# A change to a kernel

A Trainium2 kernel in raw Bass. Each change is traced through the code before it is run; then its result is given, and at the end why.

## The inputs

From the reference program:

~~~python
kernel_name = 'mk_adj_resnorm_d4_adj_r2_2a14a9'
~~~

The reference program's inputs, by name, type and shape:

~~~text
x: float32 [16, 512, 64]
adj: float32 [16, 512, 512]
nodemask: bool [16, 512]
L0_gnn_W1: float32 [64, 128]
L0_gnn_b1: float32 [128]
L0_gnn_W2: float32 [128, 64]
L0_gnn_b2: float32 [64]
L1_gnn_kernel: float32 [64, 64]
L2_gnn_gamma: float32 [64]
L2_gnn_beta: float32 [64]
L2_gnn_W: float32 [64, 64]
L2_gnn_b: float32 [64]
L3_gnn_W1: float32 [64, 64]
L3_gnn_b1: float32 [64]
L3_gnn_W2: float32 [64, 64]
L3_gnn_b2: float32 [64]
L3_gnn_W_ih: float32 [192, 64]
L3_gnn_b_ih: float32 [192]
L3_gnn_W_hh: float32 [192, 64]
L3_gnn_b_hh: float32 [192]
~~~

## The kernel

This version passes the check below. Parts that the changes do not touch are left out, as marked.

~~~python
from contextlib import ExitStack
import concourse.bass as bass
from concourse import mybir
ALU = mybir.AluOpType
ACT = mybir.ActivationFunctionType
DT = mybir.dt
F32, F16, BF16, U16, I16, I32, U8 = DT.float32, DT.float16, DT.bfloat16, DT.uint16, DT.int16, DT.int32, DT.uint8
B, N, C, H = 16, 512, 64, 128
P = 128
NT = N // P
PAIRS = B // 2
G = 16
# ... lines 13 to 15 left out
K = 6
# ... lines 17 to 20 left out
CW = 8
GROUPS = C // 8
STEEP = 64.0
TAUS = 3
# ... lines 25 to 41 stand in the diff
    for name, n, dt in FIELDS:
        views[name] = t[:, at:at + n] if dt == F32 else t[:, at:at + n].bitcast(dt)
# ... lines 44 to 67 left out
def wait(eng, sem, value):
    if not isinstance(value, int) or value > 0:
        eng.wait_ge(sem, value)
def hold(eng, sem, value, passed):
    eng.wait_ge(sem, value)
# ... lines 73 to 78 stand in the diff
    with ctx:
        def sb(name, shape, dt):
            return ctx.enter_context(nc.sbuf_tensor(name, shape, dt))
        def sem(name):
# ... lines 83 to 88 stand in the diff
        identb = sb("identb", [P, P], BF16)
        identh = sb("identh", [P, P], F16)
# ... lines 91 to 95 left out
        w0a_s = sb("w0a_s", [2 * C, H], F32)
        b0a_s = sb("b0a_s", [H, 1], F32)
        w0b_s = sb("w0b_s", [H, C], F32)
# ... lines 99 to 104 stand in the diff
        b2_s = sb("b2_s", [C + 1, C], F32)
        w3a_s = sb("w3a_s", [C, C], F32)
# ... lines 107 to 110 left out
        with ExitStack() as bank_ctx:
            ring_pair = bank_ctx.enter_context(nc.psum_tensor("ring", [P, 2, 512], F32))
            bcast = bank_ctx.enter_context(nc.psum_tensor("bcast", [P, 3, 512], F32))
            rows = [bank_ctx.enter_context(nc.psum_tensor(f"rows{i}", [P, 512], F32)) for i in range(2)]
            found_bank = bank_ctx.enter_context(nc.psum_tensor("found_bank", [P, 512], F32))
        ring = [ring_pair[:, i, :] for i in range(2)]
        nb_sum = nv_sum = ring[1][:, 0:NT]
        dense_bank = bcast[:, 2, :]
# ... lines 119 to 121 left out
        with sort_ctx:
            def ss(name, shape, dt):
                return sort_ctx.enter_context(nc.sbuf_tensor(name, shape, dt))
            keys = [ss(f"keys{n}", [P, PAIRS, N], F32) for n in range(2)]
            parts = ss("parts", [P, 3, PAIRS, N], BF16)
            steps, size = [], 0
# ... lines 128 to 133 left out
            delta = ss("delta", [P, PAIRS * N // 2], F16)
# ... lines 135 to 137 left out
            place = ss("place", [P, N], F32)
# ... lines 139 to 141 left out
            made_of = fields(stage[:, 0:CONSTS])
            at_i = stage[:, 4096:4104].bitcast(I32)
# ... lines 144 to 158 stand in the diff
        late = sb("late", [P, 4, G * C], U16)
        change, first = late[:, 0:3, :], late[:, 3, :].bitcast(BF16)
# ... lines 161 to 167 stand in the diff
        drop1, kept_t = adj_b, neigh_t
        small = sb("small", [P, 16, NT], F32)
        small_u = sb("small_u", [P, 4, NT], U16)
# ... lines 171 to 181 left out
        cnt2 = sb("cnt2", [P, 2, G * C], F16)
        words = sb("words", [P, 3, G * C], U16)
        own = words[:, 0, :].bitcast(BF16).rearrange("p (g c) -> p g c", g=G)
        sizes = words[:, 0, 0:(G - 1) * C].bitcast(F16)
        picked = sb("picked", [P, 4, TAUS, G * C], U16)
        result = sb("result", [P, 4, NT, TAUS, C], U16)
        pool12 = picked[:, :, :, :].rearrange("p w k n -> p (w k n)")
        idx_at, temps_at = 0, 3 * NT * K * C
# ... lines 190 to 200 stand in the diff
        feat_t = sum_t[0:C, :]
        pre = sb("pre", [P, NT, C], F32)
# ... lines 203 to 208 left out
        sb = outer
# ... lines 210 to 230 left out
        inv_root = sb("inv_root", [P, B, NT], F32)
        last_mom = sb("last_mom", [P, 2, B, NT], F32)
# ... lines 233 to 247 stand in the diff
        nb, en, f1, f2, s1, s2 = (small[:, n, :] for n in range(6))
        def xb(b):
            return x_all[:, :, b, :]
# ... lines 251 to 255 left out
        def _(sp):
            for t in range(0, NT, 2):
                sp.dma_start(x_all[:, t], x_in.rearrange("b (t p) c -> t p b c", p=P)[t]).then_inc(S["x_loaded"], 16)
            for dst, src in ((w0a_s[0:C, :], w0a), (w0a_s[C:2 * C, :], w0a), (b0a_s[:, :], b0a.rearrange("(h o) -> h o", o=1)), (w0b_s[:, :], w0b),
# ... lines 260 to 266 left out
                             (wih_s[C:C + 1, :], b_ih.rearrange("(o c) -> o c", o=1)),
                             (whh_s[C:C + 1, :], b_hh.rearrange("(o c) -> o c", o=1))):
# ... lines 269 to 274 stand in the diff
                    sp.dma_start(parts_d[s].rearrange("(a h) c n -> h c a n", h=2)[h], parts[C * h:C * h + C, s]).then_inc(S["parts_out"], 16)
            def load_adj(b):
                sp.dma_start(adj_f[:, :, :], adj_in[b].rearrange("(t p) n -> p t n", p=P)).then_inc(S["adj_loaded"], 16)
# ... lines 278 to 296 stand in the diff
                        hold(sp, S["row_ps"], l * UNITS, S["sp_passed"])
                    for q in range(4):
# ... lines 299 to 321 stand in the diff
                body(b, b - 1 if b else None, b - 2 if b > 1 else None)
            body(None, B - 1, B - 2)
            body(None, None, B - 1)
            sp.wait_ge(S["l1_done"], 1)
            with sp.Fori(0, B // SLOTS) as g0:
                b0 = g0 * SLOTS
                for q in range(SLOTS):
                    b = b0 + q
                    hold(sp, S["graph_done"], b + 1, S["sp_passed"])
                    sp.dma_start(adj_s[q][:, :, :], adjt_d[b]).then_inc(adjs_in[q], 16)
            for t in range(NT):
                sp.wait_ge(S["tile_done"], t + 1)
# ... lines 334 to 336 left out
        def _(g):
            n = [0]
            def made(ins):
                ins.then_inc(S["const"], 1)
                n[0] += 1
            def here():
                g.wait_ge(S["const"], n[0])
# ... lines 344 to 353 left out
            g.drain().then_inc(S["cdone"], 1)
            made(g.iota(at_i[:, 0:1], [[1, 1]], base=0, channel_multiplier=1))
            made(g.iota(column, [[1, 16], [0, 32]], base=0, channel_multiplier=0, allow_small_or_imprecise_dtypes=True))
            made(g.iota(shift, [[0, 16], [1, 32]], base=-16, channel_multiplier=0, allow_small_or_imprecise_dtypes=True))
            made(g.iota(slot, [[-4, GROUPS], [1, C]], base=0, channel_multiplier=0, allow_small_or_imprecise_dtypes=True))
# ... lines 359 to 371 stand in the diff
        def _(pe):
            mm, tp = nc.tensor.matmul, nc.tensor.transpose
            pe.wait_ge(S["cdone"], 1)
            pe.wait_ge(S["x_loaded"], 16 * NT)
            for a in range(PAIRS):
                if a >= 2:
                    pe.wait_ge(S["xT_ev"], a - 1)
# ... lines 379 to 399 left out
            def turn_adj(b, lo=0, hi=NT):
                for j in range(lo, hi):
                    for i in range(NT):
                        if j == 0:
                            pe.wait_ge(S["adjb_ready"], NT * b + i + 1)
                        if i == 0 and j >= 2:
                            pe.wait_ge(S["adjT_ev"], NT * b + j - 1)
# ... lines 407 to 409 left out
            def units(l, n):
                while l is not None and issued[0] < n:
# ... lines 412 to 417 stand in the diff
                        total(l, u - 2)
                    issued[0] += 1
            def count_neighbours(b):
                pe.wait_ge(S["neighT_ready"], b + 1)
# ... lines 422 to 424 left out
                ins.then_inc(S["nb_ps"], 1)
            def count_up(b, i):
                if i == 1:
                    pe.wait_ge(S["nb_read"], b + 1)
# ... lines 429 to 450 left out
            def chunk(b, i, n):
                u = CW * i + n
                if u >= 2:
                    pe.wait_ge(S["cw_ev"], NT * CW * b + u - 1)
                for j in range(NT):
                    ins = mm(ring[u % 2][:, :], kept_t[:, j, P * i:P * i + P], member[:, j, n // 2, 512 * (n % 2):512 * (n % 2) + 512],
                             start=(j == 0), stop=(j == NT - 1))
                ins.then_inc(S["cw_ps"], 1)
            def spread(l, u):
                k, g8 = divmod(u, GROUPS)
                at = P * (g8 % 4)
                to, behind = spread_bank(l, u)
                if u >= behind:
                    pe.wait_ge(S["hot_ready"], UNITS * l + u - behind + 1)
                for h in range(2):
# ... lines 466 to 500 stand in the diff
                    mm(dense_bank[:, C * i:C * i + C], hid_t[:, P * i:P * i + P], w0b_s[:, :], start=True, stop=False)
                    ins = mm(dense_bank[:, C * i:C * i + C], ones_row[:, :], b0b_s[:, :], start=False, stop=True)
                ins.then_inc(S["y_ps"], 1)
            def dense_turn(d):
# ... lines 505 to 507 left out
                ins.then_inc(S["x1T_ps"], 1)
            def dense_third(d):
                pe.wait_ge(S["x1T_ev"], d + 1)
# ... lines 511 to 539 left out
            def sum_first(b, i):
# ... lines 541 to 543 left out
                for g in range(G - 1):
                    ins = mm(first_sum.rearrange("p (k c) -> p k c", k=TAUS), identb[:, :], plane[:, :, C * g:C * g + C], start=(g == 0), stop=(g == G - 2),
                             skip_group_check=True)
                ins.then_inc(S["sums_ps"], 1)
            def sum_size(b, i):
# ... lines 549 to 552 left out
                ins.then_inc(S["sums_ps"], 1)
            def select(b, l):
# ... lines 555 to 560 left out
                chunk(b, 1, 5)
# ... lines 562 to 574 stand in the diff
                            sum_size(b, i)
                pe.wait_ge(S["cw_ev"], NT * CW * b + NT * CW)
            def region(t, p, l, d):
# ... lines 578 to 619 left out
                if p is not None:
                    pe.wait_ge(S["member_ready"], NT * p + NT)
                    chunk(p, 0, 0)
                    units(l, STEP[14])
                    pe.wait_ge(S["nv_read"], p + 1)
# ... lines 625 to 627 left out
                    for n in range(3, CW):
                        chunk(p, 0, n)
                units(l, UNITS)
# ... lines 631 to 637 stand in the diff
                if t is not None:
# ... lines 639 to 642 left out
                if t is not None:
                    pe.wait_ge(S["idxT_ev"], TURNS * t + TURNS)
# ... lines 645 to 730 left out
        def _(act):
            run = nc.scalar.activation
# ... lines 733 to 753 left out
            def convert_one(b, i):
                run(adj_b[:, i, :], adj_f[:, i, :], ACT.Copy, accum_out=rowsum[:, b, i:i + 1]).then_inc(S["adjb_ready"], 1)
            def convert(b):
                act.wait_ge(S["adj_loaded"], 16 * b + 16)
                act.wait_ge(S["rs_ps"], NT * b)
                for i in range(NT):
# ... lines 760 to 767 stand in the diff
                for j in range(lo, hi):
                    keep_one(b, j)
            def apart_from(b, i):
                if i == 0:
                    act.wait_ge(S["middle_ready"], b + 1)
                act.wait_ge(S["cnt_ps"], NT * b + i + 1)
                wait(act, S["drop_ready"], NT * b + i - 1)
                run(apart_of[:, i % 2, :], ring[i % 2][:, :], ACT.Abs, bias=s1[:, i:i + 1]).then_inc(S["apart_ready"], 1)
            def keep_left(b, j):
                act.wait_ge(S["rs_ps"], NT * b + j + 1)
                run(kept_t[:, j, :], ring[j % 2][:, :], ACT.Relu).then_inc(S["kept_made"], 1)
# ... lines 779 to 804 left out
            def chunk(b, i, n):
                u = CW * i + n
                if n == 0:
                    wait(act, S["tile_read"], NT * b + i - 1)
                    wait(act, S["mask_made"], NT * b + i - 1)
                if n == 2:
                    wait(act, S["tile_read"], NT * b + i)
                act.wait_ge(S["cw_ps"], NT * CW * b + u + 1)
                at = slice(512 * (n % 2), 512 * (n % 2) + 512)
                dst = cnt2[:, i % 2, at] if n < 2 else words[:, n // 2, at] if n < 6 else first[:, at]
                run(dst, ring[u % 2][:, :], ACT.Copy).then_inc(S["cw_ev"], 1)
            def mask(b, i, k):
                if k == 0:
                    act.wait_ge(S["limit_ready"], b + 1)
                    act.wait_ge(S["cw_ev"], NT * CW * b + CW * i + 2)
                    wait(act, S["mask_used"], NT * b + i - 1)
                ins = run(below[:, i % 2, k, 0:(G - 1) * C], cnt2[:, i % 2, 0:(G - 1) * C], ACT.Sigmoid,
                          bias=edge[:, i, k:k + 1], scale=-STEEP)
                if k == 2:
                    ins.then_inc(S["mask_made"], 1)
            def keep_sums(b, i):
# ... lines 826 to 841 stand in the diff
                    act.wait_ge(S["row_ps"], UNITS * l + u - HOT + 1)
                run(hot[:, u % HOT].rearrange(flat), spread_bank(l, u)[0][:, 0:2, :].rearrange(flat), ACT.Relu, bias=eq_bias[:, :]).then_inc(S["hot_ready"], 1)
            def hidden(d):
                act.wait_ge(S["h_ps"], d + 1)
                run(hid_t[:, :], dense_bank, ACT.Relu, bias=b0a_s[:, :]).then_inc(S["h_ev"], 1)
            def root_of(d, n):
                act.wait_ge(S["z_ready"], 3 * d + n + 1)
                run(inv[:, n % 2, :], small[:, 13 if n == 1 else 14, :], ACT.Sqrt).then_inc(S["sd_ready"], 1)
            def feature(d):
                act.wait_ge(S["x1T_ps"], d + 1)
                run(feat_t[:, :], dense_bank[0:C, :], ACT.Copy).then_inc(S["x1T_ev"], 1)
            def gcn_out(d):
                act.wait_ge(S["g_ps"], NT * d + NT)
                for i in range(NT):
# ... lines 856 to 865 stand in the diff
                    chunk(b, 1, 1)
# ... lines 867 to 876 left out
                chunk(b, 1, 6)
                units(l, 6)
# ... lines 879 to 903 stand in the diff
                units(l, STEP[3] + 2)
# ... lines 905 to 930 left out
                units(l, STEP[10] + 2)
# ... lines 932 to 938 stand in the diff
                    root_of(d, 2)
# ... lines 940 to 947 stand in the diff
                    keep_sum(l, d)
                if p is not None:
                    chunk(p, 1, 0)
                    chunk(p, 1, 1)
# ... lines 952 to 958 stand in the diff
                            spread(t, 1)
                spread_to[0] = 2
            replay()
# ... lines 962 to 969 stand in the diff
                l, d = b - 1 if b else None, b - 2 if b > 1 else None
# ... lines 971 to 975 left out
            run(wih_s[0:C, :], bank[0][0:C, 0, 0:3 * C], ACT.Copy).then_inc(S["w23_ready"], 1)
            run(whh_s[0:C, :], bank[0][0:C, 0, 3 * C:6 * C], ACT.Copy).then_inc(S["w23_ready"], 1)
            run(root[:, :, :], rowsum[:, :, :], ACT.Sqrt).then_inc(S["roots2"], 1)
            act.wait_ge(S["bn_var"], 1)
            run(bn_s[:, 1:2], bn_s[:, 0:1], ACT.Sqrt).then_inc(S["bn_dev"], 1)
# ... lines 981 to 1011 left out
        def _(dve):
            v = nc.vector
            tt, ts, stt = v.tensor_tensor, v.tensor_scalar, v.scalar_tensor_tensor
            count = [0]
            def did(ins):
                ins.then_inc(S["dve_chain"], 1)
                count[0] += 1
                return count[0]
            def need(n):
                if n > 0:
                    dve.wait_ge(S["dve_chain"], n)
            def then(ins):
                need(did(ins))
            def restart():
                need(count[0])
                dve.sem_clear(S["dve_chain"])
                count[0] = 0
            def tell(name):
# ... lines 1030 to 1036 stand in the diff
            did(ts(at_i[:, 3:4], at_i[:, 0:1], 31, None, ALU.bitwise_and))
# ... lines 1038 to 1049 stand in the diff
            did(ts(minus[:, :], ident[:, :], -1.0, None, ALU.mult))
            did(ts(made_of["upper"], place[:, :], own_p, None, ALU.is_ge))
            did(ts(made_of["sum_to"], slot, of16, None, ALU.is_equal))
# ... lines 1053 to 1058 stand in the diff
                return t.rearrange("q (a m w) -> q a m w", a=PAIRS, w=p)
            stays = 0
            for n, (p, r, d, m, at) in enumerate(steps):
                lo, hi, _ = sides(keys[n % 2], p, r, d)
# ... lines 1063 to 1068 stand in the diff
                stays += 1 if r else 0
            dve.wait_ge(S["step_done"], len(steps))
            dve.wait_ge(S["stay_done"], stays)
# ... lines 1072 to 1077 stand in the diff
            then(v.tensor_copy(parts[:, 1], ordered[:, :, :]))
            tell("parts_ready")
            then(tt(parts[:, 2], ordered[:, :, :], parts[:, 1], ALU.subtract))
            tell("parts_ready")
            def replay():
                for e, (p, r, d, m, at) in enumerate(reversed(steps)):
                    if e == twos:
                        tell("twos_done")
                        did(v.tensor_copy(perm[:, 0:PAIRS // 2, :].rearrange("q a (k t) -> q a t k", t=2), perm_2[:, 0:PAIRS // 2]))
                        dve.wait_ge(S["perm_made"], PAIRS + 1)
# ... lines 1088 to 1090 left out
                    else:
                        plo, phi, _ = sides(perm, p, r, d)
# ... lines 1093 to 1128 left out
            def members(b, j):
                if j == 0:
                    if b:
                        dve.wait_ge(S["cw_ps"], NT * CW * b)
                    dve.wait_ge(S["rankT_ev"], PAIRS if b else 1)
                    rank_bits(b)
                spread_g = group_of[:, j].unsqueeze(1).to_broadcast([P, G, C])
                if j:
                    dve.wait_ge(S["member_ready"], NT * b + j)
                did(tt(own[:, :, :], spread_g, group_id[:, :, :], ALU.is_equal))
                did(tt(member[:, j, 0, :].rearrange("p (g c) -> p g c", g=G), spread_g, group_id[:, :, :], ALU.is_le))
                need(count[0] - 1)
                tt(member[:, j, 1:4, :].rearrange("p s (g c) -> p s g c", g=G), own[:, :, :].unsqueeze(1).to_broadcast([P, 3, G, C]),
# ... lines 1142 to 1147 stand in the diff
                tell("neighT_ready")
            def middles(b):
                dve.wait_ge(S["nb_ps"], b + 1)
# ... lines 1151 to 1167 left out
            def limits(b):
# ... lines 1169 to 1178 left out
                    did(ts(weight[:, b % 2, :, t, 1], frac3[:, :, t], QW[t] / 4, None, ALU.mult))
                need(count[0])
# ... lines 1181 to 1202 stand in the diff
                wait(dve, S["sums_ps"], 2 * (NT * b + i) - 1)
# ... lines 1204 to 1238 stand in the diff
                n = G * C // 2
# ... lines 1240 to 1246 stand in the diff
                return result[:, n].rearrange("p t k c -> p (t k c)")
            tmp = [pool12[:, temps_at + big * n:temps_at + big * n + big] for n in range(9)]
# ... lines 1249 to 1271 left out
            rest_of, pos, none_left, base, next_at, nf_tag = cx, wh, bit, sh, x4, x8
# ... lines 1273 to 1398 left out
            def region(t_of, p, l, d):
# ... lines 1400 to 1461 left out
                if t_of is not None:
                    bits_next(t_of, l)
                    tell("idx_ready")
# ... lines 1465 to 1471 stand in the diff
                members(0, j)
# ... lines 1473 to 1605 left out
~~~

## The check

Each version is built for the chip and then run in the instruction-level simulator with its race detector on. The run must end, and the outputs must be finite and agree with the reference within bounds. A version can fail by a data race, a semaphore race, a deadlock, NaN or inf, wrong values, a read of memory that it has not written, or a refusal by the build. The simulator fills memory that was never written with NaN and refuses most reads of bytes that still belong to an earlier tile.

## Change 1, to the kernel above

~~~diff
--- before.py
+++ after.py
@@ -25,17 +25,17 @@
 FIRST, TAG = 0x7F80, 0x7C
 DEEP = 4
 HOT = 3
-NEAR = 6
-PLACES = ((6, 7, 8), (1, 4, 5, 6, 8, 9), (3, 4, 5, 6, 8, 9), (1, 3, 4, 5, 6, 7, 7, 8, 9))
-LEAD = [sum(len(p) for p in PLACES[:i]) for i in range(NT + 1)]
-AHEAD = (0, 0, 1, 3)
+LEAD = (0, 5, 10, 15, 20)
 SUM_AT = (4, 5, 6, 4)
 LATE = LEAD[NT]
-STEP = [LATE + n for n in (0, 1, 2, 4, 5, 6, 8, 10, 12, 13, 14, 16, 18, 20, 22, 24)]
+STEP = [LATE + n for n in (0, 1, 2, 4, 6, 7, 9, 11, 13, 15, 16, 18, 21, 23, 26, 28)]
 UNITS = K * GROUPS
 TURNS = K + K // 2
+BY_VECTOR = (24, 27, 30, 33, 36, 39, 42, 45)
+ROW_GROUP = (3, 1, 0, 2, 0, 2, 1, 3)
+ROW_SLOT = (0, 0, 0, 0, 1, 1, 1, 1)
 FIELDS = (("sel_a", 256, F16), ("upper", 256, BF16), ("group_id", 512, F16), ("first_tag", 512, BF16),
-          ("sum_to", 512, F32), ("one_u", 32, U16), ("ones_b", 1, BF16), ("kilo", 1, F32), ("eq_bias", 1, F32), ("iota_b", 1, F32))
+          ("sum_to", 512, F32), ("one_u", 32, U16), ("ones_b", 1, BF16), ("sel_f", 64, BF16), ("eq_bias", 1, F32))
 CONSTS = sum(n for _, n, _ in FIELDS)
 def fields(t):
     at, views = 0, {}
@@ -73,6 +73,14 @@
     eng.sem_inc(passed, 1)
 def half(g, h):
     return [(q, g * SLOTS + q, g) for q in range(h * SLOTS // 2, (h + 1) * SLOTS // 2)]
+def by_vector(l, u):
+    return l == B - 1 or u in BY_VECTOR
+def wait_evicted(eng, made_a, made_v, l, u):
+    mine = [n for n in range(UNITS) if by_vector(l, n) == by_vector(l, u)]
+    if by_vector(l, u):
+        eng.wait_ge(made_v, len(BY_VECTOR) * l + mine.index(u) + 1)
+    else:
+        eng.wait_ge(made_a, (UNITS - len(BY_VECTOR)) * l + mine.index(u) + 1)
 def build(nc, x_in, adj_in, mask_in, w0a, b0a, w0b, b0b, k1, gamma, beta, w2, b2,
           w3a, b3a, w3b, b3b, w_ih, b_ih, w_hh, b_hh, out):
     ctx = ExitStack()
@@ -83,6 +91,7 @@
             return ctx.enter_context(nc.semaphore(name))
         parts_d = nc.dram_tensor("parts_d", [3, B, C, N], BF16, kind="Internal").ap()
         adjt_d = nc.dram_tensor("adjt_d", [B, P, NT, N], BF16, kind="Internal").ap()
+        xt_d = nc.dram_tensor("xt_d", [B, C, N], F32, kind="Internal").ap()
         consts_d = nc.dram_tensor("consts_d", [P, CONSTS], F32, kind="Internal").ap()
         x_all = sb("x_all", [P, NT, B, C], F32)
         ident = sb("ident", [P, P], F32)
@@ -99,6 +108,8 @@
         b0b_s = sb("b0b_s", [1, C], F32)
         k1_s = sb("k1_s", [C, C], F32)
         rank_t = sb("rank_t", [P, NT, B, C], F16)
+        span_of = sb("span_of", [P, 2, PAIRS], F32)
+        unspan = sb("unspan", [P, 2, 2, PAIRS], F32)
         gamma_s = sb("gamma_s", [C, 1], F32)
         beta_s = sb("beta_s", [C, 1], F32)
         w2_s = sb("w2_s", [C, C], F32)
@@ -144,15 +155,16 @@
             at_f = stage[:, 4104:4112]
             column, shift = delta[:, 0:512], swap[:, 0, 0:512]
             slot = swap[:, 1, :].bitcast(F32)[:, 0:GROUPS * C]
+            column_f, fine_f, part_f = (delta[:, 512 + P * n:512 + P * n + P] for n in range(3))
+            shrink = ss("shrink", [P, PAIRS], F32)
         outer = sb
         first_ctx = ExitStack()
         def sb(name, shape, dt):
             return first_ctx.enter_context(nc.sbuf_tensor(name, shape, dt))
         consts = sb("consts", [P, CONSTS], F32)
         views = fields(consts[:, :])
-        upper, sel_a, one_u, eq_bias, iota_b = (views[n] for n in ("upper", "sel_a", "one_u", "eq_bias", "iota_b"))
+        upper, sel_a, sel_f, one_u, eq_bias = (views[n] for n in ("upper", "sel_a", "sel_f", "one_u", "eq_bias"))
         group_id, first_tag, sum_to = (views[n].rearrange("p (g c) -> p g c", c=C) for n in ("group_id", "first_tag", "sum_to"))
-        kilo = views["kilo"]
         ones_b = views["ones_b"][:, 0:1]
         below = sb("below", [P, 2, TAUS, G * C], BF16)
         table = sb("table", [P, 3, 2 * GROUPS, C], BF16)
@@ -161,7 +173,6 @@
         adj_f = late[:, :, :].rearrange("p a n -> p (a n)").bitcast(F32).rearrange("p (t n) -> p t n", t=NT)
         first_at = sb("first_at", [P, G * C], BF16)
         adj_b = sb("adj_b", [P, NT, N], BF16)
-        adj_t = late[:, 0:2, :].rearrange("p a n -> p (a n)").bitcast(BF16).rearrange("p (t n) -> p t n", t=NT)
         adj_l = sb("adj_l", [P, NT, N], BF16)
         neigh_t = sb("neigh_t", [P, NT, N], BF16)
         apart_of = sb("apart_of", [P, 2, N], F16)
@@ -190,11 +201,11 @@
         idx = pool12[:, idx_at:idx_at + 2 * NT * K * C].bitcast(F16).rearrange("p (t k b d e) -> p t k b d e", t=NT, k=K, b=4, d=2)
         idx_b = pool12[:, idx_at + 2 * NT * K * C:idx_at + 3 * NT * K * C].bitcast(BF16).rearrange("p (t n) -> p t n", t=NT)
         idx_t = sb("idx_t", [P, K, N], F16)
-        idx_bt = sb("idx_bt", [P, 3, N], BF16)
-        near = sb("near", [P, NEAR, N], BF16)
+        fine_t = sb("fine_t", [P, 2, K // 2, N], BF16)
+        fine_rows = sb("fine_rows", [P, 2 * K, N], BF16)
+        x_t = sb("x_t", [C, N], F32)
         hot = sb("hot", [P, HOT, 2, N], BF16)
         prod = sb("prod", [P, DEEP, N], F32)
-        x_now = sb("x_now", [P, NT, C], F32)
         agg = sb("agg", [P, NT, C], F32)
         hid_t = sb("hid_t", [P, N], F32)
         sum_t = sb("sum_t", [P, N], F32)
@@ -233,15 +244,15 @@
         last_dev = sb("last_dev", [P, B, NT], F32)
         names = """x_loaded w_loaded const cdone xT_ps xT_ev step_done stay_done swap_ready swap_used parts_ready
             parts_out rank_ready rankT_ps rankT_ev mask_ready mT_ps adj_loaded adjb_ready adjT_ps adjT_ev adj_out
-            first_picked size_picked sums_ps sums_ev tagged perm_made twos_done stage_ready stage_out consts_in neighT_ready nb_ps middle_ready apart_ready cnt_ps drop_ready rs_ps kept_made kept_ready nv_ps nv_read member_ready cw_ps cw_ev
+            first_picked size_picked sums_ps sums_ev perm_made twos_done stage_ready stage_out consts_in neighT_ready nb_ps middle_ready apart_ready cnt_ps drop_ready rs_ps kept_made kept_ready nv_ps nv_read member_ready cw_ps cw_ev
             tile_read limit_ready mask_made mask_used idx_ready idxT_ps idxT_ev table_in adjl_in bc_ps place_ps
-            near_ready hot_ready row_ps prod_ready found_ps x_copied nb_read sum_ps sum_ev x1T_ps x1T_ev gcn_ev h_ps h_ev y_ps z_ready
+            hot_ready row_ps prod_by_act prod_by_dve found_ps nb_read sum_ev xt_out span_ready unspan_in x_t_in x1T_ps x1T_ev gcn_ev h_ps h_ev y_ps z_ready
             sd_ready x1_ready tr_ps split_ready g_ps dve_chain out_done sp_passed pe_passed w23_ready wT_ps
             l1_done bT_ps bn_read bn_var bn_dev bn_shift b2f_ps w2f_ready roots2 cur_ready xt_ps xt_ev lin_ps
             cut_ready agg_ps var_ready dev_ready x3_ready ht_ps ht_ev m1_ps m1_ev m2_ps cut2_ready msg_ps msg_ev
             gate_ps rz_ready cand_ready new_ready graph_done last_var last_dev_ready tile_done""".split()
         S = {n: sem(n) for n in names}
-        near_in = [sem(f"near_in{q}") for q in range(NEAR)]
+        fine_in = [sem(f"fine_in{g8}") for g8 in range(GROUPS)]
         adjs_in = [sem(f"adjs_in{q}") for q in range(SLOTS)]
         block = ctx.enter_context(nc.Block())
         flat = "p a b -> p (a b)"
@@ -269,6 +280,14 @@
                 sp.dma_start(dst, src).then_inc(S["w_loaded"], 16)
             sp.wait_ge(S["stage_ready"], 1)
             sp.dma_start(consts_d, stage[:, 0:CONSTS]).then_inc(S["stage_out"], 16)
+            sp.wait_ge(S["xT_ev"], PAIRS)
+            for h in range(2):
+                sp.dma_start(xt_d.rearrange("(a h) c n -> h c a n", h=2)[h], keys[0][C * h:C * h + C]).then_inc(S["xt_out"], 16)
+            sp.wait_ge(S["span_ready"], 1)
+            for h in range(2):
+                for to in range(2):
+                    sp.dma_start(unspan[C * to:C * to + C, 0:2 - to, h],
+                                 span_of[C * h:C * h + C, 0:2 - to]).then_inc(S["unspan_in"], 16)
             for s in range(3):
                 sp.wait_ge(S["parts_ready"], s + 1)
                 for h in range(2):
@@ -278,19 +297,20 @@
             sp.wait_ge(S["parts_out"], 96)
             load_adj(0)
             sp.dma_start(consts[:, :], consts_d).then_inc(S["consts_in"], 16)
-            def places(l, lo, hi):
-                for u in range(lo, hi):
-                    k, g8 = divmod(u, GROUPS)
-                    row = (k % 2) * C + 8 * g8
-                    if u == 0:
-                        hold(sp, S["idxT_ev"], TURNS * l + TURNS, S["sp_passed"])
-                    if u >= NEAR:
-                        hold(sp, S["prod_ready"], UNITS * l + u - NEAR + 1, S["sp_passed"])
-                    sp.dma_start(near[:, u % NEAR, :],
-                                 idx_bt[row:row + 8, k // 2, :].unsqueeze(1).to_broadcast([8, 16, N])).then_inc(near_in[u % NEAR], 16)
+            def place_fine(l):
+                hold(sp, S["idxT_ev"], TURNS * l + TURNS, S["sp_passed"])
+                if l == 0:
+                    sp.wait_ge(S["cdone"], 4)
+                slots_of = fine_rows[:, :, :].rearrange("p (q s e) n -> p q s e n", s=2, e=2)
+                for s in range(2):
+                    for g8 in range(GROUPS):
+                        row, to = s * C + 8 * g8, 32 * ROW_GROUP[g8]
+                        for n in range(2):
+                            sp.dma_start(slots_of[to + 8 * n:to + 8 * n + 8, :, s, ROW_SLOT[g8], :],
+                                         fine_t[row:row + 8, n, :, :]).then_inc(fine_in[g8], 16)
             def store_adj(b):
                 hold(sp, S["adjT_ev"], NT * b + NT, S["sp_passed"])
-                sp.dma_start(adjt_d[b], adj_t[:, :, :]).then_inc(S["adj_out"], 16)
+                sp.dma_start(adjt_d[b], neigh_t[:, :, :]).then_inc(S["adj_out"], 16)
             def body(b, l, d):
                 if l is not None:
                     if l:
@@ -299,23 +319,17 @@
                         for s in range(3):
                             sp.dma_start(table[32 * q:32 * q + 32, s, :, 16 * q:16 * q + 16],
                                          parts_d[s, l].rearrange("(g q) (a e) -> q a g e", q=4, e=16)[q]).then_inc(S["table_in"], 16)
-                    places(l, 0, NEAR)
+                    place_fine(l)
                 if d is not None:
                     if d:
                         hold(sp, S["g_ps"], d * NT, S["sp_passed"])
                     hold(sp, S["adj_out"], 16 * d + 16, S["sp_passed"])
                     sp.dma_start(adj_l[:, :, :], adjt_d[d]).then_inc(S["adjl_in"], 16)
-                if l is not None:
-                    places(l, NEAR, LATE)
+                    sp.dma_start(x_t[:, :], xt_d[d]).then_inc(S["x_t_in"], 16)
                 if b is not None and b + 1 < B:
                     hold(sp, S["mask_used"], NT * b + NT, S["sp_passed"])
                     load_adj(b + 1)
-                if l is not None:
-                    places(l, LATE, LATE + 6)
-                if b is not None and b + 1 < B:
                     store_adj(b + 1)
-                if l is not None:
-                    places(l, LATE + 6, UNITS)
             store_adj(0)
             sp.wait_ge(S["cdone"], 3)
             for b in range(B):
@@ -359,13 +373,21 @@
             made(g.iota(made_of["group_id"], [[1, G], [0, C]], base=0, channel_multiplier=0, allow_small_or_imprecise_dtypes=True))
             made(g.memset(made_of["one_u"], 1.0))
             made(g.memset(made_of["ones_b"], 1.0))
-            made(g.memset(made_of["kilo"], 1024.0))
+            made(g.iota(column_f, [[1, 8], [0, 16]], base=0, channel_multiplier=0, allow_small_or_imprecise_dtypes=True))
+            made(g.iota(fine_f, [[0, 8], [1, 16]], base=0, channel_multiplier=0, allow_small_or_imprecise_dtypes=True))
             here()
             g.drain().then_inc(S["cdone"], 1)
             g.wait_ge(S["parts_out"], 96)
             made(g.memset(below[:, :, :, (G - 1) * C:], 1.0))
             made(g.memset(first_at[:, (G - 1) * C:], 0.0))
             made(g.memset(table[:, :, :, :], 0.0))
+            here()
+            made(g.memset(unspan[C:P, 1], 0.0))
+            here()
+            g.drain().then_inc(S["cdone"], 1)
+            g.wait_ge(S["rank_ready"], 1)
+            g.wait_ge(S["swap_ready"], len(steps))
+            made(g.memset(fine_rows[:, :, :], 1.0))
             here()
             g.drain().then_inc(S["cdone"], 1)
         @block.tensor
@@ -412,6 +434,7 @@
                     u = issued[0]
                     if u + 2 < UNITS:
                         spread(l, u + 2)
+                    away(l, u)
                     lookup(l, u)
                     if u % 2 and u >= 3:
                         total(l, u - 3)
@@ -466,35 +489,42 @@
                     r = 32 * (2 * h + g8 // 4)
                     ins = mm(to[:, h, :], sel_a[r:r + 32, at:at + P], idx_t[r:r + 32, k, :], start=True, stop=True, tile_position=(r, 0))
                 ins.then_inc(S["bc_ps"], 1)
+            def away(l, u):
+                k, g8 = divmod(u, GROUPS)
+                if l == 0 and u == 0:
+                    pe.wait_ge(S["cdone"], 4)
+                if u < 2 * GROUPS:
+                    pe.wait_ge(fine_in[g8], 64 * l + 32 * k + 32)
+                if u >= 2:
+                    wait_evicted(pe, S["prod_by_act"], S["prod_by_dve"], l, u - 2)
+                r = 32 * ROW_GROUP[g8]
+                mm(rows[u % 2][:, :], sel_f[r:r + 32, :], fine_rows[r:r + 32, 2 * k + ROW_SLOT[g8], :], start=True, stop=False,
+                   tile_position=(r, 0), skip_group_check=True)
             def lookup(l, u):
                 k, g8 = divmod(u, GROUPS)
                 if u == 0:
                     pe.wait_ge(S["table_in"], 192 * l + 192)
                 pe.wait_ge(S["hot_ready"], UNITS * l + u + 1)
-                if u >= 2:
-                    pe.wait_ge(S["prod_ready"], UNITS * l + u - 1)
                 for h in range(2):
                     for s in range(3):
-                        ins = mm(rows[u % 2][C * h:C * h + C, :], table[:, s, GROUPS * h + g8, :], hot[:, u % HOT, h, :], start=(s == 0), stop=(s == 2))
+                        ins = mm(rows[u % 2][C * h:C * h + C, :], table[:, s, GROUPS * h + g8, :], hot[:, u % HOT, h, :], start=False, stop=(s == 2),
+                                 skip_group_check=True)
                 ins.then_inc(S["row_ps"], 1)
             def total(l, u):
                 g8, h = u % GROUPS, u % 2
                 if u == 0 and not (isinstance(l, int) and l == 0):
                     pe.wait_ge(S["sum_ev"], l)
-                pe.wait_ge(S["prod_ready"], UNITS * l + u + 1)
+                wait_evicted(pe, S["prod_by_act"], S["prod_by_dve"], l, u)
                 mm(found_bank[C * h:C * h + C, :], sum_to[:, g8, :], prod[:, u % DEEP, :], start=(u < 2), stop=(u == UNITS - 1),
                    skip_group_check=True).then_inc(S["found_ps"], 1)
-            def gather(l):
-                hold(pe, S["x_copied"], l + 1, S["pe_passed"])
-                for i in range(NT):
-                    ins = mm(found_bank[0:C, P * i:P * i + P], x_now[:, i, :], ident[:, :], start=False, stop=(i == NT - 1), skip_group_check=True)
-                ins.then_inc(S["sum_ps"], 1)
             def dense_first(d):
                 pe.wait_ge(S["sum_ev"], d + 1)
                 if d:
                     pe.wait_ge(S["z_ready"], 3 * d)
                 pe.wait_ge(S["sums_ev"], 2 * NT * min(d + 3, B))
-                mm(dense_bank[:, :], w0a_s[:, :], sum_t[:, :], start=True, stop=True).then_inc(S["h_ps"], 1)
+                pe.wait_ge(S["x_t_in"], 16 * d + 16)
+                mm(dense_bank[:, :], w0a_s[:, :], sum_t[:, :], start=True, stop=False)
+                mm(dense_bank[:, :], w0a_s[0:C, :], x_t[:, :], start=False, stop=True).then_inc(S["h_ps"], 1)
             def dense_second(d):
                 pe.wait_ge(S["h_ev"], d + 1)
                 for i in range(NT):
@@ -562,13 +592,13 @@
                 sum_first(b, 0)
                 sum_size(b, 0)
                 chunk(b, 1, 6)
-                units(l, LEAD[1] + 1)
+                units(l, LEAD[1])
                 chunk(b, 1, 7)
                 for i in range(1, NT):
                     for s in range(10):
                         if i + 1 < NT and s < CW:
                             chunk(b, i + 1, s)
-                        units(l, min(LEAD[i] + AHEAD[i] + s, LEAD[i + 1]))
+                        units(l, min(LEAD[i] + (s + 1) // 2, LEAD[i + 1]))
                         if s == SUM_AT[i] - 1:
                             sum_first(b, i)
                         if s == SUM_AT[i]:
@@ -631,7 +661,6 @@
                 if l is not None:
                     total(l, UNITS - 2)
                     total(l, UNITS - 1)
-                    gather(l)
                 if p is not None:
                     chunk(p, 1, 0)
                     chunk(p, 1, 1)
@@ -760,8 +789,7 @@
                     convert_one(b, i)
             def keep_one(b, j):
                 act.wait_ge(S["adjT_ps"], NT * b + j + 1)
-                run(neigh_t[:, j, :], ring[j % 2][:, :].bitcast(BF16)[:, 0:N], ACT.Copy)
-                run(adj_t[:, j, :], ring[j % 2][:, :].bitcast(BF16)[:, 0:N], ACT.Copy).then_inc(S["adjT_ev"], 1)
+                run(neigh_t[:, j, :], ring[j % 2][:, :].bitcast(BF16)[:, 0:N], ACT.Copy).then_inc(S["adjT_ev"], 1)
             def keep_turned(b, lo, hi):
                 if lo == 0:
                     act.wait_ge(S["cw_ps"], NT * CW * b)
@@ -826,16 +854,20 @@
                 act.wait_ge(S["sums_ps"], 2 * (NT * b + i) + 2)
                 run(result[:, 3, i, :, :].rearrange(flat).bitcast(BF16), first_sum, ACT.Copy).then_inc(S["sums_ev"], 1)
                 run(result[:, 0, i, :, :].rearrange(flat), size_sum, ACT.Copy).then_inc(S["sums_ev"], 1)
-                if i + 1 < NT:
-                    tag(b, i + 1)
-            def tag(b, i):
-                act.wait_ge(S["cw_ev"], NT * CW * b + CW * i + 2)
-                run(sizes, cnt2[:, i % 2, 0:(G - 1) * C], ACT.Relu, bias=kilo).then_inc(S["tagged"], 1)
             spread_to = [0]
             def units(l, n):
-                while l is not None and spread_to[0] < min(n, UNITS):
-                    spread(l, spread_to[0])
+                while l is not None and spread_to[0] < min(n, UNITS + 2):
+                    u = spread_to[0]
+                    if u < UNITS:
+                        spread(l, u)
+                    if not by_vector(l, u - 2):
+                        evict(l, u - 2)
                     spread_to[0] += 1
+            def evict(l, u):
+                act.wait_ge(S["row_ps"], UNITS * l + u + 1)
+                if u >= DEEP:
+                    act.wait_ge(S["found_ps"], UNITS * l + u - DEEP + 1)
+                run(prod[:, u % DEEP, :], rows[u % 2][:, :], ACT.Relu).then_inc(S["prod_by_act"], 1)
             def spread(l, u):
                 act.wait_ge(S["bc_ps"], UNITS * l + u + 1)
                 if u >= HOT:
@@ -856,10 +888,13 @@
                     ins = run(scaled[:, i, :], dense_bank[:, C * i:C * i + C], ACT.Relu, scale=inv[:, 1, i:i + 1])
                 ins.then_inc(S["gcn_ev"], 1)
             def keep_sum(l, d):
-                act.wait_ge(S["sum_ps"], l + 1)
+                act.wait_ge(S["found_ps"], UNITS * l + UNITS)
+                if l == 0:
+                    act.wait_ge(S["unspan_in"], 64)
+                    act.wait_ge(S["cdone"], 3)
                 if d is not None:
                     act.wait_ge(S["tr_ps"], d + 1)
-                run(sum_t[:, :], found_bank[:, :], ACT.Copy).then_inc(S["sum_ev"], 1)
+                run(sum_t[:, :], found_bank[:, :], ACT.Identity, bias=unspan[:, 1, l % 2, l // 2:l // 2 + 1], scale=unspan[:, 0, l % 2, l // 2:l // 2 + 1]).then_inc(S["sum_ev"], 1)
             def select(b, l):
                 if not b:
                     chunk(b, 1, 0)
@@ -879,25 +914,20 @@
                 chunk(b, 1, 7)
                 mask(b, 1, 2)
                 for i in range(1, NT):
-                    level = LEAD[i] + AHEAD[i] + 2
+                    level = LEAD[i] + 2
                     for s in range(10):
                         if i + 1 < NT:
                             if s == 2:
                                 mask(b, i + 1, 0)
-                                units(l, min(level + 2, LEAD[i + 1] + 2))
+                                units(l, min(level + 1, LEAD[i + 1] + 2))
                                 mask(b, i + 1, 1)
-                                units(l, min(level + 3, LEAD[i + 1] + 2))
                                 mask(b, i + 1, 2)
                             if s < CW:
                                 chunk(b, i + 1, s)
-                        units(l, min(level + s, LEAD[i + 1] + 2))
+                        units(l, min(level + (s + 1) // 2, LEAD[i + 1] + 2))
                         if s == SUM_AT[i] + 1:
                             keep_sums(b, i)
-                if l is not None:
-                    run(x_now[:, :, :], xb(l), ACT.Copy).then_inc(S["x_copied"], 1)
             def region(t, p, l, d):
-                if l is not None and t is None:
-                    run(x_now[:, :, :], xb(l), ACT.Copy).then_inc(S["x_copied"], 1)
                 units(l, STEP[0] + 2)
                 if d is not None:
                     hidden(d)
@@ -932,7 +962,7 @@
                 if p is not None:
                     keep_left(p, 2)
                     keep_left(p, 3)
-                units(l, UNITS)
+                units(l, UNITS + 2)
                 if p is not None:
                     chunk(p, 0, 0)
                 if d is not None:
@@ -940,8 +970,6 @@
                 if p is not None:
                     for n in range(1, CW):
                         chunk(p, 0, n)
-                        if n == 1:
-                            tag(p, 0)
                     for k in range(TAUS):
                         mask(p, 0, k)
                 if l is not None:
@@ -952,7 +980,11 @@
                 if t is not None:
                     for u in range(TURNS):
                         act.wait_ge(S["idxT_ps"], TURNS * t + u + 1)
-                        run(idx_t[:, u, :] if u < K else idx_bt[:, u - K, :], rows[u % 2][:, :].bitcast(F16 if u < K else BF16)[:, 0:N], ACT.Copy).then_inc(S["idxT_ev"], 1)
+                        if u < K:
+                            run(idx_t[:, u, :], rows[u % 2][:, :].bitcast(F16)[:, 0:N], ACT.Copy).then_inc(S["idxT_ev"], 1)
+                        else:
+                            run(fine_t[:, 0, u - K, :], rows[u % 2][:, :].bitcast(BF16)[:, 0:N], ACT.Copy)
+                            run(fine_t[:, 1, u - K, :], rows[u % 2][:, :].bitcast(BF16)[:, 0:N], ACT.Square).then_inc(S["idxT_ev"], 1)
                         if u == 3:
                             spread(t, 0)
                         if u == 6:
@@ -962,8 +994,6 @@
             act.wait_ge(S["consts_in"], 16)
             for n in range(CW):
                 chunk(0, 0, n)
-                if n == 1:
-                    tag(0, 0)
             for k in range(TAUS):
                 mask(0, 0, k)
             for b in range(B):
@@ -1030,7 +1060,7 @@
                 need(count[0])
                 v.engine_nop().then_inc(S[name], 1)
             dve.wait_ge(S["cdone"], 2)
-            m31, m15, of16, own_p, own_32, less_16 = (at_f[:, n:n + 1] for n in range(6))
+            m31, m15, of16, own_p, own_32, less_16, less_8, is_16 = (at_f[:, n:n + 1] for n in range(8))
             did(ts(at_i[:, 1:2], at_i[:, 0:1], 15, None, ALU.bitwise_and))
             did(ts(at_i[:, 2:3], at_i[:, 0:1], 4, 3, ALU.logical_shift_right, ALU.bitwise_and))
             did(ts(at_i[:, 4:5], at_i[:, 0:1], 6, 5, ALU.logical_shift_right, ALU.logical_shift_left))
@@ -1038,12 +1068,13 @@
             did(v.tensor_copy(own_p, at_i[:, 0:1]))
             need(count[0])
             did(v.tensor_copy(m15, at_i[:, 1:2]))
-            did(v.tensor_copy(made_of["iota_b"], at_i[:, 1:2]))
             did(tt(of16, at_i[:, 2:3], at_i[:, 4:5], ALU.add))
             did(v.tensor_copy(own_32, at_i[:, 3:4]))
             did(v.tensor_copy(m31, at_i[:, 3:4]))
             need(count[0])
             did(ts(less_16, own_32, -16.0, None, ALU.add))
+            did(ts(less_8, own_32, -8.0, None, ALU.add))
+            did(ts(is_16, own_32, 16.0, None, ALU.is_equal))
             then(ts(m31, m31, -16.0, None, ALU.add))
             then(tt(m31, m31, m31, ALU.mult))
             did(ts(made_of["eq_bias"], m31, -0.5, None, ALU.mult))
@@ -1053,6 +1084,11 @@
             did(ts(made_of["first_tag"], made_of["group_id"], 1.0 / 32, 1.0 + 2.0 / 32, ALU.mult, ALU.add))
             then(stt(out=shift, in0=column, scalar=own_32, in1=shift, op0=ALU.is_equal, op1=ALU.mult))
             then(stt(out=made_of["sel_a"], in0=column, scalar=less_16, in1=shift, op0=ALU.is_equal, op1=ALU.add))
+            did(stt(out=part_f, in0=column_f, scalar=own_32, in1=fine_f, op0=ALU.is_equal, op1=ALU.mult))
+            then(stt(out=fine_f, in0=fine_f, scalar=is_16, in1=fine_f, op0=ALU.mult, op1=ALU.mult))
+            then(stt(out=part_f, in0=part_f, scalar=2.0, in1=fine_f, op0=ALU.mult, op1=ALU.subtract))
+            then(ts(column_f, column_f, less_8, None, ALU.is_equal))
+            then(tt(made_of["sel_f"], part_f, column_f, ALU.subtract))
             tell("stage_ready")
             dve.wait_ge(S["xT_ev"], PAIRS)
             def apart(t, m, p):
@@ -1063,6 +1099,8 @@
                 new_lo, new_hi, _ = sides(keys[1 - n % 2], p, r, d)
                 wait(dve, S["step_done"], n)
                 wait(dve, S["stay_done"], stays)
+                if n == 1:
+                    dve.wait_ge(S["xt_out"], 32)
                 tt(apart(swapped[:, at:at + PAIRS * m * p], m, p), lo, hi, ALU.is_gt)
                 tt(new_lo, lo, hi, ALU.min)
                 tt(new_hi, lo, hi, ALU.max).then_inc(S["step_done"], 1)
@@ -1072,6 +1110,15 @@
             ordered = keys[len(steps) % 2]
             dve.wait_ge(S["stage_out"], 16)
             dve.wait_ge(S["perm_made"], PAIRS)
+            did(v.tensor_copy(span_of[:, 1, :], ordered[:, :, 0]))
+            then(tt(shrink[:, :], ordered[:, :, N - 1], ordered[:, :, 0], ALU.subtract))
+            then(ts(shrink[:, :], shrink[:, :], 1e-30, None, ALU.max))
+            then(ts(span_of[:, 0, :].bitcast(I32), shrink[:, :].bitcast(I32), 0x7F800000, None, ALU.bitwise_and))
+            tell("span_ready")
+            then(ts(shrink[:, :].bitcast(I32), span_of[:, 0, :].bitcast(I32), -1.0, float(0x7F000000), ALU.mult, ALU.add))
+            for a in range(PAIRS):
+                did(ts(ordered[:, a, :], ordered[:, a, :], span_of[:, 1, a:a + 1], shrink[:, a:a + 1], ALU.subtract, ALU.mult))
+            need(count[0])
             then(v.tensor_copy(parts[:, 0], ordered[:, :, :]))
             tell("parts_ready")
             then(tt(ordered[:, :, :], ordered[:, :, :], parts[:, 0], ALU.subtract))
@@ -1142,6 +1189,7 @@
                    shares[:, :, j, :].unsqueeze(2).to_broadcast([P, 3, G, C]), ALU.mult).then_inc(S["member_ready"], 1)
             def clear_own(b):
                 dve.wait_ge(S["adjT_ev"], NT * b + NT)
+                dve.wait_ge(S["adj_out"], 16 * b + 16)
                 for j in range(NT):
                     own_block = neigh_t[:, j, P * j:P * j + P]
                     did(tt(own_block, own_block, identb[:, :], ALU.is_gt))
@@ -1181,22 +1229,20 @@
                 for t in range(3):
                     did(ts(weight[:, b % 2, :, t, 0], weight[:, b % 2, :, t, 1], -1.0, QW[t], ALU.mult, ALU.add))
                 need(count[0])
-            def value(l, u):
-                dve.wait_ge(near_in[u % NEAR], 16 * (UNITS // NEAR * l + u // NEAR + 1))
+            def evict(l, u):
                 dve.wait_ge(S["row_ps"], UNITS * l + u + 1)
                 if u >= DEEP:
                     dve.wait_ge(S["found_ps"], UNITS * l + u - DEEP + 1)
-                stt(out=prod[:, u % DEEP, :], in0=near[:, u % NEAR, :], scalar=iota_b[:, :], in1=rows[u % 2][:, :], op0=ALU.is_equal, op1=ALU.mult).then_inc(S["prod_ready"], 1)
-            valued = [0]
+                ts(prod[:, u % DEEP, :], rows[u % 2][:, :], 0.0, None, ALU.max).then_inc(S["prod_by_dve"], 1)
+            evicted = [0]
             def units(l, n):
-                while l is not None and valued[0] < n:
-                    value(l, valued[0])
-                    valued[0] += 1
+                while l is not None and evicted[0] < n:
+                    if by_vector(l, evicted[0]):
+                        evict(l, evicted[0])
+                    evicted[0] += 1
             def select(b, i, l):
                 cnt = cnt2[:, i % 2]
                 last, starts = (G - 1) * C, picked[:, 3].bitcast(BF16)
-                def place(p):
-                    units(l, LEAD[i] + sum(1 for n in PLACES[i] if n <= p))
                 def pick(w):
                     did(tt(picked[:, w], below[:, i % 2], change[:, w, :].unsqueeze(1).to_broadcast([P, TAUS, G * C]), ALU.mult))
                 dve.wait_ge(S["cw_ev"], NT * CW * b + CW * i + 2)
@@ -1204,35 +1250,27 @@
                 need(count[0])
                 for k in range(TAUS):
                     did(ts(starts[:, k, 0:last], cnt[:, 0:last], above[:, i, k:k + 1], None, ALU.is_equal))
-                place(0)
                 dve.wait_ge(S["cw_ev"], NT * CW * b + CW * i + 6)
                 need(count[0])
-                if i == 0:
-                    dve.wait_ge(S["adj_out"], 16 * b + 16)
                 did(tt(change[:, 1:3, 0:last], words[:, 1:3, 0:last], words[:, 1:3, C:], ALU.bitwise_xor))
                 did(v.tensor_copy(change[:, 1:3, last:], words[:, 1:3, 0:C]))
-                place(1)
                 dve.wait_ge(S["cw_ev"], NT * CW * b + CW * i + CW)
                 then(ts(first[:, :].bitcast(U16), first[:, :].bitcast(U16), FIRST, None, ALU.bitwise_and))
                 tt(first_at[:, 0:last], first[:, C:], first_tag[:, 1:, :].rearrange(flat), ALU.mult).then_inc(S["tile_read"], 1)
-                place(2)
                 dve.wait_ge(S["tile_read"], NT * b + i + 1)
                 need(count[0])
                 tt(starts[:, :, 0:last], starts[:, :, 0:last], first_at[:, 0:last].unsqueeze(1).to_broadcast([P, TAUS, last]), ALU.mult).then_inc(S["first_picked"], 1)
-                dve.wait_ge(S["tagged"], NT * b + i + 1)
+                then(ts(sizes, cnt[:, 0:last], 1024.0, None, ALU.add))
                 did(tt(sizes[:, C:], sizes[:, C:], cnt[:, 0:last - C], ALU.subtract))
-                place(3)
+                units(l, LEAD[i + 1])
                 need(count[0])
                 wait(dve, S["sums_ps"], 2 * (NT * b + i))
                 dve.wait_ge(S["mask_made"], NT * b + i + 1)
                 if i == 0 and b:
                     dve.wait_ge(S["idxT_ps"], TURNS * b)
                 tt(picked[:, 0].bitcast(F16)[:, :, 0:last], below[:, i % 2, :, 0:last], sizes.unsqueeze(1).to_broadcast([P, TAUS, last]), ALU.mult).then_inc(S["size_picked"], 1)
-                place(4)
                 pick(1)
-                place(5)
                 tt(picked[:, 2], below[:, i % 2], change[:, 2, :].unsqueeze(1).to_broadcast([P, TAUS, G * C]), ALU.mult).then_inc(S["mask_used"], 1)
-                place(6)
                 need(count[0])
                 dve.wait_ge(S["mask_used"], NT * b + i + 1)
                 a = picked[:, 1:3].rearrange("p w k n -> p (w k) n")
@@ -1240,7 +1278,6 @@
                 while n > C:
                     then(tt(a[:, :, 0:n], a[:, :, 0:n], a[:, :, n:2 * n], ALU.bitwise_xor))
                     n //= 2
-                    place({256: 7, 128: 8, 64: 9}[n])
                 did(tt(result[:, 1:3, i, :, :], picked[:, 1:3, :, 0:C], picked[:, 1:3, :, C:2 * C], ALU.bitwise_xor))
             big = NT * TAUS * C
             def r3(n):
@@ -1465,7 +1502,7 @@
                 units(l, UNITS)
                 if d is not None:
                     gcn_done(d)
-                valued[0] = 0
+                evicted[0] = 0
                 restart()
             replay()
             for j in range(NT):
~~~

### Trace

1. Hunks in order.
- Constants: `NEAR`, `PLACES`, `AHEAD` go; `LEAD` and `STEP` change; `BY_VECTOR`, `ROW_GROUP`, `ROW_SLOT` come; the field `sel_f` replaces `kilo` and `iota_b`.
- `by_vector` and `wait_evicted`: semaphores `prod_by_act`, `prod_by_dve`.
- Buffers: `xt_d`, `span_of`, `unspan`, `shrink`, `fine_t`, `fine_rows`, `x_t` added; `adj_t`, `idx_bt`, `near`, `x_now` removed.
- SP queue: `xt_d` stores, `unspan` loads, `place_fine`, the `x_t` load, `store_adj` from `neigh_t`.
- GpSimd: iotas for `sel_f`, memsets of `unspan` and `fine_rows`, `cdone` up to 4.
- TensorE: `away` into `rows`, `lookup` with start=False, `gather` removed, a second matmul in `dense_first`.
- ScalarE: `tag` removed, `evict` added, `keep_sum` with scale and bias, `fine_t` evacuation.
- VectorE: `sel_f`, span scaling, `clear_own` wait, `evict`, `sizes` made locally.

2. What does `sel_f` hold? `column_f` is m//16 and `fine_f` is m%16 = c. Rows 0..7 get 2c where the column matches. Row 16 gets -c². Rows 8..15 get -1 where the column equals `less_8`. With rows f, f² and 1, the product is 2cf - f² - c² = -(f-c)². The largest square, 225, is exact in bf16. The formula holds.

3. Does a wrong fine place vanish under ReLU? `shrink` has exponent 254-E, so it is 2^-e, and scaled values lie in [0, 2). The nearest wrong place is penalised by only 1. The table value is multiplied by `hot`, which is the ReLU of an expression biased by -0.5 times a square. Such a selection works only for a weight of at most 0.5, and that keeps the product below 1. The encoding of the index is left out, so this closes by inference. The same holds for the weights summing to 1, which the bias `unspan[:, 1, ...]` needs: the line setting `QW` is left out.

4. Are the `unspan` halves right? For to=0 both planes are loaded; for to=1 only `0:1`. The bias of partitions 64..127 is the GpSimd zero. `keep_sum` waits `unspan_in` 64, the sum of all four DMAs, and `cdone` 3. The x term now comes from `x_t` through `w0a_s[0:C, :]`, under `x_t_in` 16d+16. Reloading `x_t` for d is held behind `g_ps` d*NT, after the previous dense stage. These close.

5. Is `keys[0]` saved before the sort reuses it? Step n=0 writes keys[1]; n=1 writes keys[0] and waits `xt_out` 32, the total of two DMAs. Closed by that wait.

6. Does the index of `fine_rows` agree? The writer's view (q s e) gives 4q+2s+e; the reader uses 2k+ROW_SLOT with k = 2q+s, the same number. The pairs of group and slot are g8=0:(3,0), 1:(1,0), 2:(0,0), 3:(2,0), 4:(0,1), 5:(2,1), 6:(1,1), 7:(3,1), all distinct. Rows 16..31 of each group stay 1.0 from the memset, which `cdone` 4 orders before both the DMAs and PE.

7. PSUM `rows`: `away(l, u)` writes bank u%2 with start=True over 128 partitions, then `lookup` adds onto set bits. For u≥2 `wait_evicted(..., u - 2)` guards reuse. For u=0 and 1 the last users were the index transposes, and the `fine_in` wait is meant to imply `idxT_ev` = TURNS*l+TURNS, since `place_fine` is held on it; even an early increment follows that hold. Closed.

8. Can ScalarE evict unit -2? `units` would do so at u=0, but `spread_to[0] = 2` is set after `spread(t, 0)` and `spread(t, 1)`, so the first evicted unit is 0. For u=4 the evict needs `found_ps` 1; PE issues total 0 and 1 after lookup 3. The last is unit 47 on the n=`UNITS + 2` call. VectorE's counts are 8l plus an index, and for l=15 it is 120 + u + 1; they match. No cycle shows in the printed lines; parts of the region ordering are left out.

9. `fine_in`, per g8. `place_fine(l)` runs `for s in range(2): for g8 ...: for n in range(2)`, each DMA with `.then_inc(fine_in[g8], 16)`. For g8=0, l=0: s=0 adds 32, s=1 adds 32, and no wait on SP stands between them. The final count is 64. The reader waits `64 * l + 32 * k + 32`: at u=0, 32; at u=8, 64. The value 64 is a total. Is 32 reached only by the s=0 pair?

10. Suppose all four DMAs are in flight. Each has 8 rows outermost, so k is 8. By the Trainium skill's DMA page, the SP sequencer writes the other 16-8 increments at once, with no data landed. Four DMAs give 4*8 = 32. So `pe.wait_ge(fine_in[0], 32)` can pass before any s=0 row has landed. The page warns of exactly this case, two DMAs in flight sharing a semaphore, and says completion is not FIFO per issuing engine. Does anything else hold PE? `away(0, 0)` also waits `cdone` 4, which concerns the memset only; `hot_ready` is waited in `spread` and in `lookup`, and concerns `idx_t`. Neither orders the s=0 data. The removed code had one semaphore per `near` slot, and each slot's next DMA was held behind `prod_ready`, so its counts were unambiguous.

11. Is the overlap real in order of issue? SP sends the s=1 DMA of g8=0 sixteen DMAs after the first, with only issue time between. The PE wait at 32 can stand open meanwhile, so increments of either s can meet it. The data behind it, `fine_rows` slots 4q+0+e, would then also be read unordered. The same happens for every g8 and every l, at 64l+32.

12. Remaining places. `fine_t` for t = l+1 is rewritten by ScalarE after `idxT_ps`; PE issued those transposes after waiting 64l+64 on all eight semaphores, so the DMA reads are over. `neigh_t` is altered only after `adj_out` 16b+16, in `clear_own`. `sizes` is written by VectorE after the earlier tile's `mask_used` wait, which a later instruction in a strict FIFO increments. `change` no longer aliases an adjacency staging buffer, so the removed `adj_out` wait has no reader left. Operands: `ts` with two fp32 pointer scalars is legal, and ScalarE and VectorE read `rows` from PSUM. SBUF grows by about 10 KiB net in the first context, but the total cannot be formed from the printed lines.

13. Weighing: the arithmetic, the bank use and the eviction counts hold where printed. The one fault followed to its end is the intermediate wait on `fine_in[g8]`: with 64 increments in flight, the value 32 can be met by the wrong DMAs. A detector of ambiguous waits should report it at the first `away`. The doubt is whether the check treats DMAs of one queue as finishing in order, plus the unseen weights and space. The forecast is a semaphore race.

Verdict before the run: it fails with a semaphore race (chance of passing: 34 in 100).

### Result

The version failed with a data race.

~~~text
RaceCondition: Single-core race (core 0)
WRITE(fine_rows) without proper synchronization with prior op READ(perm) which is PE instruction #125, but this WRITE is only synchronized with PE instructions through #124.
Prior Instruction I-1297 :  PE Matmult wait:S[rank_ready]>=1 out=[dt.float16@ring_set:[[2048, 128], [1, 128]]] in=[dt.float16@identh_set:[[128, 128], [1, 128]], dt.float16@perm_set:[[4096, 128], [1, 128]]] start_tensor_calc=True stop_tensor_calc=True is_transpose=True tile_size=(128, 128) tile_position=(0, 0) 
Current Instruction I-1140 :  PL Memset wait:S[swap_ready]>=45 out=[dt.bfloat16@fine_rows_set:[[6144, 128], [1, 6144]]] mode=Const constant=16256  update:S[const]++1
~~~

## Trying a fix

The message names GpSimd's memset of `fine_rows` (I-1140) against a read of `perm` by PE instruction #125 (I-1297), a transpose that waits `rank_ready` >= 1. The two tensors share bytes, as first-context tensors likely reuse sort space. The new lines put `g.wait_ge(S["rank_ready"], 1)` and the `swap_ready` wait, 45 here, before the memset. `rank_ready` says that `perm` may be read, so it releases the memset and the transposes together; PE is covered only through #124. The memset needs a count made after the reads: `rankT_ev` at `PAIRS`, the total that `members` awaits, likely raised as ScalarE evacuates each pair. `away` has a kindred slip, found in steps 9 to 11: 64l+32 on `fine_in[g8]` can be reached without the s=0 data. Only 64l+64 proves all four DMAs.

~~~diff
--- before.py
+++ after.py
@@ -386,5 +386,5 @@
             here()
             g.drain().then_inc(S["cdone"], 1)
-            g.wait_ge(S["rank_ready"], 1)
+            g.wait_ge(S["rankT_ev"], PAIRS)
             g.wait_ge(S["swap_ready"], len(steps))
             made(g.memset(fine_rows[:, :, :], 1.0))
@@ -494,6 +494,6 @@
                 if l == 0 and u == 0:
                     pe.wait_ge(S["cdone"], 4)
-                if u < 2 * GROUPS:
-                    pe.wait_ge(fine_in[g8], 64 * l + 32 * k + 32)
+                if u < GROUPS:
+                    pe.wait_ge(fine_in[g8], 64 * l + 64)
                 if u >= 2:
                     wait_evicted(pe, S["prod_by_act"], S["prod_by_dve"], l, u - 2)
~~~

With `rankT_ev` at `PAIRS` the memset should follow every transpose of `perm`, and through them `rank_ready`. `members` of graph 1 already needs that count, while `cdone` 4 is first needed for the lookups of graph 0 beside graph 1, so no cycle shows. `place_fine` issues all its DMAs without a wait between them, so 64l+64 is reachable. The left-out rank turns, the shifted addresses and the unseen weights are the risk; a further fault may have been hidden. Chance of passing: 66 in 100.

The patched version deadlocked.

~~~text
DeadlockException: Deadlock detected!
simulate(): machine quiescent with 40 timeline(s) still parked — deadlock:
  core 0 I-159: parked on SemWait { wait: SyncWait { sync_type: semaphore, id: 157, ant_name: Some("row_ps"), wait_mode: sem_ge_imm, wait_value: Some(48), wait_reg: None }, receive_overhead_ns: 0 }
  core 0 I-22361: parked on SemWait { wait: SyncWait { sync_type: semaphore, id: 157, ant_name: Some("row_ps"), wait_mode: sem_ge_imm, wait_value: Some(47), wait_reg: None }, receive_overhead_ns: 4 }
  core 0 I-2836: parked on DeviceAcquire { device: Engine { engine: PE, component: WAIT_STAGE }, role: OTHER, parts: DeviceParts { mask: 65535, mode: 0 } }
  core 0 I-2836: parked on SemWait { wait: SyncWait { sync_type: semaphore, id: 144, ant_name: Some("cw_ev"), wait_mode: sem_ge_imm, wait_value: Some(65), wait_reg: None }, receive_overhead_ns: 29 }
[cut]
~~~

### A second try, on top of the first

The first fault is gone; a deadlock that it hid shows now, and the message is cut after four entries. PE I-2836 waits `cw_ev` 65 = 32*2+2-1, which is `chunk(2, 0, 2)`. The parked wait for `row_ps` 47 fits ScalarE's `evict(0, 46)`; SP's 48 is the next graph's hold. PE has run `units(l, STEP[14])`, STEP[14] = 20+26 = 46, so lookups end at 45, and it likely issues 46 and 47 only after `chunk(p, 0, 7)`. ScalarE's changed `units(l, UNITS + 2)` stands before its first `chunk(p, 0, 0)` copy and demands those rows: a cycle. `units(l, UNITS)` there still spreads 47 and evicts through 45. Units 46 and 47, neither in `BY_VECTOR`, belong after the chunk copies, and before `keep_sum` where p is None.

~~~diff
--- before.py
+++ after.py
@@ -963,5 +963,5 @@
                     keep_left(p, 2)
                     keep_left(p, 3)
-                units(l, UNITS + 2)
+                units(l, UNITS)
                 if p is not None:
                     chunk(p, 0, 0)
@@ -971,7 +971,9 @@
                     for n in range(1, CW):
                         chunk(p, 0, n)
+                    units(l, UNITS + 2)
                     for k in range(TAUS):
                         mask(p, 0, k)
                 if l is not None:
+                    units(l, UNITS + 2)
                     keep_sum(l, d)
                 if p is not None:
~~~

PE can now get its chunk copies, issue lookups 46 and 47, and then meet their evictions before its last two totals. `evict` 46 and 47 need `found_ps` 43 and 44, given after lookup 45. The second call does nothing where the first has run, so `prod_by_act` still counts 40 per graph. The risk is later: regions with d have not yet run, several of their lines are left out, and the final values have not been compared. Chance of passing: 66 in 100.

The patched version passed the check.

The patched version passed the check; it was not run on a chip. The patch cures the race and the deadlock; the `fine_in` hunk was never tested alone. It makes the k=0 lookups wait for the s=1 DMAs, an order that a semaphore for each `g8` and `s` would not need. The lines that raise `rankT_ev` are left out; that `PAIRS` comes after the reads of `perm` was inferred from names, and the passing run bears it out. "only after `chunk(p, 0, 7)`" guessed wrongly at left-out lines 625 to 627. "40 per graph" is false for graph 15: VectorE evicts all its units. "evicts through 45" is one too many for ScalarE: 45 is in `BY_VECTOR`, so the last unit that ScalarE can evict in that call is 44.

## Why change 1 failed

A write into reused bytes must follow the last use of the old buffer, here a read, and a signal that starts a reader does not show that it has finished; the rule comes from the message and the code. The version before had no `fine_rows` memset to order.

The second rule: an engine must not wait for another's later work ahead of a step that the other needs to get there. PE stood at its chunk 2, for which ScalarE had still to copy chunk 0. Before the change VectorE made the products, and ScalarE's units waited for spreads that PE issues two units ahead.

A chip would be exposed to the first fault too. The Trainium skill's architecture page says that engines run independently and synchronise only through semaphores, so the memset can put 1.0 patterns over bytes of `perm` that PE has yet to read. That damage was not run.

The trace in hindsight. Step 6 missed the fault. Its sentence on `cdone` 4 holds, but it followed the memset only forward ("which `cdone` 4 orders before both the DMAs and PE") and assumed that its bytes were free beforehand. No step asked who owned them. The printed `sort_ctx`, then `first_ctx`, and the wait on `rank_ready`, a producer's signal, raised that question, with `rankT_ps` and `rankT_ev` in the name list.

Step 8's "No cycle shows in the printed lines" was too quick, and the second run showed the cycle. ScalarE called `units(l, UNITS + 2)` before `chunk(p, 0, 0)`, while PE's printed `units(l, STEP[14])` ends with unit 45. Setting the two engines' last unit counts side by side raises the question; where PE issues units 46 and 47 rests partly on left-out lines.

The `fine_in` count in steps 9 to 11 recounts correctly (4 × 8 = 32). The s=1 increments are ordered neither after the wait for 32 nor after the s=0 increments that it counted, so the wait is a race. It was not what the first run reported, and the first patch removed it, so no run has shown it.

Step 12's "`change` no longer aliases an adjacency staging buffer" is false as written: `change` and `adj_f` are both views of `late`. Only `adj_t` is gone, and it was `adj_t` whose store `adj_out` counted, so the step's conclusion about the removed wait holds.

To carry over. When a new buffer lives in memory that an earlier phase used, check that its first write, memsets included, is ordered, directly or through other waits, after the last use of every old buffer there, and not merely after the signal that starts that use. When an engine takes over a wait, check that nothing which the awaited engine needs first stands behind it.
